# Graph layer: three-layer ELU network with residual normalisation over nodes and edges

A Trainium2 kernel in raw Bass, and a series of changes to it. Each change is traced through the code, then its result is given.

The kernel runs a software pipeline of `STEPS_END` steps over `ITEMS`: dense row blocks, edge groups and one last item. In step `c` the tensor engine issues `layer1` for item `c - 1`, `layer2` for item `c - 3` and `layer3` for item `c - 5`, while the scalar engine computes exponentials and squares and the vector engine forms the ELU outputs, the norm and a sort of edge keys spread over steps 1 to 34. The buffers `l1_ps` and `l2_ps` alternate, `z_ps` rotates over three, and `side_ps`, a single PSUM bank, carries transposes and edge sums. The sync queue loads and stores dense rows and the GpSimd queue gathers rows by index. Counting semaphores order all engines, and the tensor, scalar and vector engines each issue a fixed sequence through `run(parts, beside)`.

## The inputs

The reference program's inputs, by name, type and shape:

~~~text
x: float32 [50000, 128]
src: int32 [12500]
dst: int32 [12500]
edge_attr_128: float32 [12500, 128]
L0_gnn_W0: float32 [256, 128]
L0_gnn_b0: float32 [128]
L0_gnn_W2: float32 [128, 128]
L0_gnn_b2: float32 [128]
L0_gnn_W3: float32 [128, 128]
L0_gnn_b3: float32 [128]
~~~

## The kernel

This version passes the check below. Parts that the changes do not touch are left out, as marked.

~~~python
from contextlib import ExitStack
import concourse.bass as bass
from concourse import mybir
ALU = mybir.AluOpType
ACT = mybir.ActivationFunctionType
AX_X = mybir.AxisListType.X
F32 = mybir.dt.float32
BF16 = mybir.dt.bfloat16
I32 = mybir.dt.int32
P = 128
J = 4
EPS = 1e-5
SKIP = 65536.0
ID_BITS = 14
KEY_MASK = 65535
SIGN = 31
TOP = 2 ** 30
PAD = 2.0 ** 127
def gnn_resnorm(nc, x, src, attr, W0, b0, W2, b2, W3, b3, x_items, pairs, word_rows, key_rows, out):
    N, F = x.shape
    E = src.shape[0]
    EP = 125
    EC = E // EP
    assert F == P and E == EP * EC and EC % J == 0 and EC <= P
    assert N <= KEY_MASK and N < SKIP and E <= 2 ** ID_BITS and E < P * P
    ROWS = J * P
    COLS = J * EP
    ND = -(-N // ROWS)
    NE = EC // J
    WORD_ROWS = -(-E // P)
    ROW_BITS = 9
    assert ROWS == 1 << ROW_BITS
    SLOTS = 4
    SUM_SLOTS = 3
    X_SLOTS = 5
    KEY_SLOTS = 3
    AHEAD = 3
    Z = 3
    H = 3
    X = 7
    ROOT_SLOTS = 2
    DENSE_BETWEEN = 2
    ITEMS = [("dense", d) for d in range(ND - DENSE_BETWEEN * (NE - 1))]
    for g in range(NE):
        ITEMS.append(("edge", g))
        if g < NE - 1:
            ITEMS += [("dense", len(ITEMS) - g - 1 + n) for n in range(DENSE_BETWEEN)]
    LAST = len(ITEMS)
    ITEMS.append(("last", 0))
    NI = len(ITEMS)
    DENSE_AT = [c for c in range(NI) if ITEMS[c][0] == "dense"]
    EDGE_AT = [c for c in range(NI) if ITEMS[c][0] == "edge"]
    assert [ITEMS[c][1] for c in DENSE_AT] == list(range(ND)) and [ITEMS[c][1] for c in EDGE_AT] == list(range(NE))
    ALONE = 6
    ROOTS = [(c, c + 1) for c in range(0, NI - ALONE, 2)] + [(c,) for c in range(NI - ALONE, NI)]
    ROOT_OF = [r for r in range(len(ROOTS)) for c in ROOTS[r]]
    assert [c for items in ROOTS for c in items] == list(range(NI))
    LOG = 7
    def distances(k, low, high):
        return [1 << b for b in reversed(range(k)) if low <= b < high]
    first = sum(([("flip", k - 1, 0)] * (k > 1) + [("compare", k, d) for d in distances(k, 0, LOG)]
                 for k in range(1, LOG + 1)), [])
    GROUP = 4
    GROUPS = [first[n:n + GROUP] for n in range(0, len(first), GROUP)]
    TURNED = []
    for k in range(LOG + 1, 2 * LOG + 1):
        for run_of in ([("flip", k - 1, 0)] + [("compare", k, d >> LOG) for d in distances(k, LOG, 2 * LOG)],
                       [("take", k, 0)] + [("compare", k, d) for d in distances(k, 0, LOG)]):
            TURNED.append(len(GROUPS))
            half = len(run_of) if len(run_of) <= GROUP else -(-len(run_of) // 2)
            GROUPS += [run_of[n:n + half] for n in range(0, len(run_of), half)]
    DONE = [1]
    for group in GROUPS:
        DONE.append(DONE[-1] + len(group))
    NET_AT = [1]
    for group in GROUPS:
        NET_AT.append((NET_AT[-1] + len(group)) % 2)
    OUT_STEP = [c + 7 if len(ROOTS[ROOT_OF[c]]) == 2 else c + 6 for c in range(NI)]
    SORT_AT = 1
    KEY_AT = SORT_AT + len(GROUPS)
    PAIR_X = {3 + 13 * g // 8: g for g in range(NE)}
    PAIR_ATTR = {2 + 13 * g // 8: g for g in range(NE)}
    SUM_LEAD = 2
    SUM_AT = [EDGE_AT[g] - SUM_LEAD - (g == NE - 1) for g in range(NE)]
    SUMS = {SUM_AT[g]: g for g in range(NE)}
    END_AT = SUM_AT[-1] + 1
    STEPS_END = NI + 7
    FUSED_FROM = 10
    WARM_UP = 6
    PROMPT = min(d for d in range(ND) if OUT_STEP[DENSE_AT[d]] > DENSE_AT[ND - 1 - AHEAD])
    assert max(PAIR_X) + 4 < min(SUMS) and KEY_AT + 6 < min(SUMS)
    assert SUM_AT[-1] > EDGE_AT[-2] - 1 and END_AT + 2 == EDGE_AT[-1] and EDGE_AT[-1] + 1 == LAST
    with ExitStack() as ctx:
        def sb(name, shape, dt=F32):
            return ctx.enter_context(nc.sbuf_tensor(name, shape, dt))
        def psum(name):
            return ctx.enter_context(nc.psum_tensor(name, [P, J * P], F32))
        def sem(name):
            return ctx.enter_context(nc.semaphore(name))
        side_ps = psum("side_ps")
        l1_ps = [psum(f"l1_ps{k}") for k in range(2)]
        l2_ps = [psum(f"l2_ps{k}") for k in range(2)]
        z_ps = [psum(f"z_ps{k}") for k in range(Z)]
        w0x = sb("w0x", [P, P])
        w0e = sb("w0e", [P, P])
        w2 = sb("w2", [P, P])
        w3 = sb("w3", [P, P])
        w3c = sb("w3c", [P, P])
        b_in = sb("b_in", [P, 3])
        w3_sum = sb("w3_sum", [P, 1])
        w3_mean = sb("w3_mean", [P, 1])
        minus_one = sb("minus_one", [P, 1])
        bias_x = sb("bias_x", [P, 1])
        bias1 = sb("bias1", [P, 1])
        neg_b0 = sb("neg_b0", [P, 1])
        b0_plus = sb("b0_plus", [P, 1])
        neg_bias1 = sb("neg_bias1", [P, 1])
        bias2 = sb("bias2", [P, 1])
        neg_bias2 = sb("neg_bias2", [P, 1])
        bias_rest = sb("bias_rest", [P, 1])
        bias_low = sb("bias_low", [P, 1], BF16)
        bias_parts = sb("bias_parts", [P, 3])
        bias_rows = sb("bias_rows", [P, P], BF16)
        ones_row = sb("ones_row", [P, J * P], BF16)
        eps = sb("eps", [P, 1])
        diff_i = sb("diff_i", [P, P], I32)
        diff = sb("diff", [P, P])
        prow_i = sb("prow_i", [P, 1], I32)
        prow_f = sb("prow_f", [P, 1])
        ident = sb("ident", [P, P])
        center = sb("center", [P, P])
        zeros = sb("zeros", [P, P])
        next_row = sb("next_row", [P, P])
        first_row = sb("first_row", [P, P])
        last_row = sb("last_row", [P, P])
        word_i = sb("word_i", [P, P], I32)
# ... lines 137 to 161 left out
        end_mask = sb("end_mask", [P, EC])
        keyB = sb("keyB", [P, KEY_SLOTS, COLS])
        same = sb("same", [P, 2 * J, EP])
        x_early = sb("x_early", [P, SLOTS, J, P])
        pair_edge = sb("pair_edge", [P, EC, 2 * P])
        dense_need = sb("dense_need", [P, EC], I32)
# ... lines 168 to 185 left out
        rstd = sb("rstd", [P, 2, 2 * J])
        o_sb = sb("o_sb", [P, SLOTS, J * P])
        w0x_loaded = sem("w0x_loaded")
        w0e_loaded = sem("w0e_loaded")
# ... lines 190 to 199 left out
        bias_x_ready = sem("bias_x_ready")
        parts_split = sem("parts_split")
        bias_rows_ready = sem("bias_rows_ready")
        bias1_ready = sem("bias1_ready")
        neg_b0_ready = sem("neg_b0_ready")
        below_ready = sem("below_ready")
        net_done = sem("net_done")
        net_turned = sem("net_turned")
        keyA_ready = sem("keyA_ready")
        keys_stored = sem("keys_stored")
        key_ready = sem("key_ready")
        edge_ready = sem("edge_ready")
        words_stored = sem("words_stored")
        words_loaded = sem("words_loaded")
        words_turned = sem("words_turned")
        key_mm = sem("key_mm")
        target_known = sem("target_known")
        target_turned = sem("target_turned")
        target_ready = sem("target_ready")
        ends_ready = sem("ends_ready")
        same_ready = sem("same_ready")
        same_free = sem("same_free")
        sum_ready = sem("sum_ready")
        parts_ready = sem("parts_ready")
        last_ready = sem("last_ready")
        last_turned = sem("last_turned")
        last_sum_ready = sem("last_sum_ready")
        end_sum_mm = sem("end_sum_mm")
        end_sum_ready = sem("end_sum_ready")
        x_end_loaded = sem("x_end_loaded")
        turn_ready = sem("turn_ready")
        xT_ready = sem("xT_ready")
        edge_xT_ready = sem("edge_xT_ready")
        l1_ready = sem("l1_ready")
        exp1_ready = sem("exp1_ready")
        min1_ready = sem("min1_ready")
        h1_ready = sem("h1_ready")
        l2_ready = sem("l2_ready")
        exp2_ready = sem("exp2_ready")
        min2_ready = sem("min2_ready")
        h2_ready = sem("h2_ready")
        z_ready = sem("z_ready")
        ssq_ready = sem("ssq_ready")
        log_ready = sem("log_ready")
        seed_ready = sem("seed_ready")
        newton_step = sem("newton_step")
        rstd_ready = sem("rstd_ready")
        o_ready = sem("o_ready")
        keyB_loaded = [sem(f"keyB_loaded{k}") for k in range(KEY_SLOTS)]
        x_fetched = [sem(f"x_fetched{k}") for k in range(SLOTS)]
        x_paired = [sem(f"x_paired{k}") for k in range(SLOTS)]
        attr_paired = sem("attr_paired")
        pair_got = [sem(f"pair_got{k}") for k in range(SLOTS)]
        dense_out = sem("dense_out")
        x_loaded = [sem(f"x_loaded{k}") for k in range(X_SLOTS)]
        stored = [sem(f"stored{k}") for k in range(SLOTS)]
        scattered = sem("scattered")
        scatter_on = sem("scatter_on")
        def at_least(eng, semaphore, value):
            if value > 0:
                eng.wait_ge(semaphore, value)
        def got(g):
            return 16 * J * (g // SLOTS + 1)
        def is_dense(c):
            return ITEMS[c][0] == "dense"
        def item_in(c):
            return 0 <= c < NI
        def blocks(c):
            return 1 if c == LAST else J
        def rows(c):
            return P if is_dense(c) else EC if c == LAST else EP
        def cols(c):
            return blocks(c) * rows(c)
        def root_cols(r):
            return (P, 2 * J) if len(ROOTS[r]) == 2 else (rows(ROOTS[r][0]), blocks(ROOTS[r][0]))
        def root_at(c):
            return J * ROOTS[ROOT_OF[c]].index(c)
        def fused(s):
            return FUSED_FROM <= s < KEY_AT and s % 2 == 0
        def spared(s):
            return s < KEY_AT and not fused(s)
        def below_count(c):
            return sum(spared(n + 1) for n in range(c + 1))
        def run(parts, beside):
            beside = list(beside)
            for part in parts:
                part()
                if beside:
                    beside.pop(0)()
            for part in beside:
                part()
        block = ctx.enter_context(nc.Block())
        @block.sync
        def _(sp):
            sp.dma_start(src_i[0:EP, :], src.rearrange("(p c) -> p c", p=EP)).then_inc(src_loaded, 16)
            sp.dma_start(w0x[:], W0[0:P, :]).then_inc(w0x_loaded, 16)
            for k, b in enumerate((b0, b2, b3)):
                sp.dma_start(b_in[:, k:k + 1], b.rearrange("(p a) -> p a", a=1)).then_inc(b_loaded, 16)
            def rows_of(ap, d):
                first = N - ROWS if d == ND - 1 else d * ROWS
                return ap[first:first + ROWS, :].rearrange("(p j) f -> p (j f)", p=P)
            def load(d):
                if d >= X_SLOTS:
                    sp.wait_ge(xT_ready, d - X_SLOTS + 1)
                sp.dma_start(x_sb[:, d % X_SLOTS, :], x_items[d * P:(d + 1) * P, :]).then_inc(x_loaded[d % X_SLOTS], 16)
            def store(d):
                sp.wait_ge(o_ready, DENSE_AT[d] + 1)
                if d == ND - 1:
                    sp.wait_ge(stored[(d - 1) % SLOTS], 16 * ((d - 1) // SLOTS + 1))
                sp.dma_start(rows_of(out, d), o_sb[:, d % SLOTS, :]).then_inc(stored[d % SLOTS], 16)
            def confirm(d):
                sp.wait_ge(stored[d % SLOTS], 16 * (d // SLOTS + 1))
                sp.sem_inc(dense_out, 1)
                confirmed[0] = d
            confirmed = [-1]
            def pair_x(g):
                k = g % SLOTS
                sp.wait_ge(x_fetched[k], 16 * J * (g // SLOTS + 1))
                sp.dma_start(pairs.rearrange("(p c) f -> p c f", p=EP)[:, J * g:J * g + J, 0:P],
                             x_early[0:EP, k, :, :]).then_inc(x_paired[k], 16)
            def pair_attr(g):
                last = min(E, ROWS * (g + 1))
                sp.dma_start(pairs[ROWS * g:last, P:2 * P], attr[ROWS * g:last, :]).then_inc(attr_paired, 16)
            def load_keys(g):
                k = g % KEY_SLOTS
                at_least(sp, same_ready, J * (g - KEY_SLOTS + 1))
                sp.dma_start(keyB[:, k, :],
                             key_rows[g * COLS:g * COLS + COLS].rearrange("(a e) -> a e", a=1).to_broadcast([P, COLS]))\
                    .then_inc(keyB_loaded[k], 16)
            for c in range(1, AHEAD):
                load(c)
            sp.dma_start(w0e[:], W0[P:2 * P, :]).then_inc(w0e_loaded, 16)
            for c in range(STEPS_END):
                if c == KEY_AT:
                    sp.wait_ge(net_done, DONE[-1])
                    sp.dma_start(word_rows.rearrange("(c e) -> c e", e=P), net[0:WORD_ROWS, NET_AT[-1], :]).then_inc(words_stored, 16)
                if c == KEY_AT + 1:
                    sp.wait_ge(words_stored, 16)
                    sp.dma_start(words[0:EC, :], word_rows[0:E].rearrange("(c e) -> c e", e=EP)).then_inc(words_loaded, 16)
                if item_in(c) and is_dense(c) and ITEMS[c][1] + AHEAD < ND:
                    load(ITEMS[c][1] + AHEAD)
                if item_in(c - 7) and is_dense(c - 7):
                    d = ITEMS[c - 7][1]
                    store(d)
                    if d >= PROMPT:
                        while confirmed[0] < d:
                            confirm(confirmed[0] + 1)
                    elif d >= 2:
                        confirm(d - 2)
                if c in PAIR_ATTR:
                    pair_attr(PAIR_ATTR[c])
                if c in PAIR_X:
                    pair_x(PAIR_X[c])
                if c == KEY_AT + 3:
                    sp.wait_ge(keyA_ready, 1)
                    sp.dma_start(key_rows.rearrange("(c e) -> c e", e=EP), keyA[0:EC, :]).then_inc(keys_stored, 16)
                if c == KEY_AT + 5:
                    sp.wait_ge(keys_stored, 16)
                    for g in range(KEY_SLOTS):
                        load_keys(g)
                if c in SUMS and SUMS[c] + KEY_SLOTS < NE:
                    load_keys(SUMS[c] + KEY_SLOTS)
        @block.gpsimd
        def _(pool):
# ... lines 364 to 369 left out
            def fetch_x(g):
                k = g % SLOTS
                at_least(pool, x_paired[k], 16 * (g // SLOTS))
                for j in range(J):
                    nc.gpsimd.indirect_dma_start(
                        out=x_early[0:EP, k, j, :], out_offset=None, in_=x[:, :],
                        in_offset=bass.IndirectOffsetOnAxis(ap=src_i[0:EP, J * g + j:J * g + j + 1], axis=0),
                    ).then_inc(x_fetched[k], 16)
            def gather(g):
                k = g % SLOTS
                if g >= SLOTS:
                    pool.wait_ge(pair_got[k], got(g - SLOTS))
                for c in range(J * g, J * g + J):
                    nc.gpsimd.indirect_dma_start(
                        out=pair_edge[0:EP, c, :], out_offset=None, in_=pairs[:, :],
                        in_offset=bass.IndirectOffsetOnAxis(ap=edge_i[0:EP, c:c + 1], axis=0),
                    ).then_inc(pair_got[k], 16)
            def may_scatter(c):
                need = pool.value_load(dense_need[0:1, c:c + 1], min_val=1, max_val=ND)
                pool.wait_ge(dense_out, need)
                pool.sem_inc(scatter_on, 1)
# ... lines 391 to 402 left out
            for g in range(NE):
                fetch_x(g)
            for k in range(SLOTS):
                pool.wait_ge(x_paired[k], 16 * len(range(k, NE, SLOTS)))
            pool.wait_ge(attr_paired, 16 * NE)
            pool.wait_ge(edge_ready, 1)
# ... lines 409 to 426 left out
        def _(pe):
            T = nc.tensor
            def warm_up():
                pe.wait_ge(zeros_made, 1)
                for k in range(WARM_UP):
                    T.matmul(z_ps[2][:, 0:P], zeros[:], zeros[:], start=True, stop=True)
            def bias2_product():
                pe.wait_ge(w2_loaded, 16)
                T.matmul(z_ps[0][:, 0:1], w2[:], minus_one[:], start=True, stop=True).then_inc(setup_mm, 1)
            def bias_x_products():
                pe.wait_ge(b_loaded, 16 * 3)
                pe.wait_ge(w3c_ready, 1)
                T.matmul(z_ps[1][:, 0:1], center[:], b_in[:, 2:3], start=True, stop=False)
                T.matmul(z_ps[1][:, 0:1], w3c[:], minus_one[:], start=False, stop=True).then_inc(setup_mm, 1)
            def bias1_product():
                pe.wait_ge(bias_x_ready, 1)
                T.matmul(z_ps[2][:, 0:1], w0x[:], bias_x[:], start=True, stop=True).then_inc(setup_mm, 1)
            def turn_b0():
                pe.wait_ge(parts_split, 1)
                T.transpose(side_ps[0:3, 3 * P:4 * P], bias_parts[:], ident[:]).then_inc(setup_mm, 1)
            def turn_net(n):
                pe.wait_ge(net_done, DONE[TURNED[n]])
                T.transpose(side_ps[:, (n % 2) * P:(n % 2 + 1) * P], net[:, NET_AT[TURNED[n]], :], ident[:])\
                    .then_inc(net_turned, 1)
            def turn_words():
                pe.wait_ge(words_loaded, 16)
                T.transpose(side_ps[0:EP, P:P + EC], words[0:EC, :], ident[0:EC, 0:EC]).then_inc(words_turned, 1)
            def row_keys():
                pe.wait_ge(keyA_ready, 2)
                T.matmul(side_ps[0:EC, 3 * P:3 * P + 1], next_row[0:EC, 0:EC], end_next[0:EC, :], start=True, stop=True)
                pe.wait_ge(key_ready, 1)
                T.matmul(side_ps[:, 0:EC], first_row[0:EP, :], key[0:EP, :], start=True, stop=True)
                T.matmul(side_ps[:, P:P + EC], last_row[0:EP, :], key[0:EP, :], start=True, stop=True).then_inc(key_mm, 1)
            def turn_target():
                pe.wait_ge(target_known, 1)
                pe.wait_ge(ends_ready, 1)
                T.transpose(side_ps[0:EP, 2 * P:2 * P + EC], target[0:EC, :], ident[0:EC, 0:EC]).then_inc(target_turned, 1)
            def sums(g):
                def some(half):
                    def do():
                        if half == 0:
                            pe.wait_ge(pair_got[g % SLOTS], got(g))
                            at_least(pe, sum_ready, g)
                        for j in range(2 * half, 2 * half + 2):
                            c = J * g + j
                            pe.wait_ge(same_ready, c + 1)
                            T.matmul(side_ps[:, j * EP:(j + 1) * EP], pair_edge[0:EP, c, P:2 * P], same[0:EP, c % (2 * J), :],
                                     start=True, stop=True).then_inc(same_free, 1)
                    return do
                if g == 0:
                    pe.wait_ge(target_ready, 1)
                else:
                    pe.wait_ge(edge_xT_ready, g)
                return [some(0), some(1)]
            def turn_last():
                pe.wait_ge(last_ready, 1)
                T.transpose(side_ps[0:EC, 0:P], lastT[:], ident[:]).then_inc(last_turned, 1)
            def end_sums():
                pe.wait_ge(edge_xT_ready, NE)
                T.matmul(side_ps[:, P:P + EC], last_sum[0:EC, :], end_mask[0:EC, :], start=True, stop=True)\
                    .then_inc(end_sum_mm, 1)
            def add_bias(ps, n, done):
                T.matmul(ps, bias_rows[0:3, :], ones_row[0:3, 0:n], start=False, stop=True).then_inc(done, 1)
            def layer1(s, c):
# ... lines 491 to 502 left out
                if alone:
                    mm.then_inc(l1_ready, 1)
                elif is_dense(c):
                    add_bias(ps, n, l1_ready)
                elif c == LAST:
                    pe.wait_ge(end_sum_ready, 1)
                    T.matmul(ps, w0e[:], end_sumT[:, :], start=False, stop=True).then_inc(l1_ready, 1)
# ... lines 510 to 513 left out
            def turn(c):
# ... lines 515 to 517 left out
                else:
                    pe.wait_ge(pair_got[ITEMS[c][1] % SLOTS], got(ITEMS[c][1]))
                if c == LAST:
                    pe.wait_ge(end_sum_ready, 1)
                elif c == EDGE_AT[-1]:
                    pe.wait_ge(last_sum_ready, 1)
                else:
                    pe.wait_ge(sum_ready, ITEMS[c][1] + 1)
                for j in range(blocks(c)):
                    rows_in = x_end[0:q, :] if c == LAST else pair_edge[0:q, J * ITEMS[c][1] + j, 0:P]
                    mm = T.transpose(side_ps[:, j * q:(j + 1) * q], rows_in, ident[0:q, 0:q])
                mm.then_inc(turn_ready, 1)
            def layer2(c):
                n = cols(c)
                pe.wait_ge(h1_ready, c + 1)
                at_least(pe, h2_ready, c - 1)
                T.matmul(l2_ps[c % 2][:, 0:n], w2[:], h1[:, c % H, 0:n], start=True, stop=True).then_inc(l2_ready, 1)
            def layer3(c):
                q = rows(c)
                pe.wait_ge(h2_ready, c + 1)
                if is_dense(c):
                    pe.wait_ge(xT_ready, ITEMS[c][1] + 1)
                at_least(pe, o_ready, c - Z + 1)
                for j in range(blocks(c)):
                    z = z_ps[c % Z][0:q, j * P:(j + 1) * P]
                    T.matmul(z, xT[:, c % X, j * q:(j + 1) * q], center[:], start=True, stop=False)
                    mm = T.matmul(z, h2[:, c % H, j * q:(j + 1) * q], w3c[:], start=False, stop=True)
                mm.then_inc(z_ready, 1)
            warm_up()
            pe.wait_ge(w0x_loaded, 16)
            for c in range(STEPS_END):
                if c == 7:
                    pe.wait_ge(bias1_ready, 1)
                if c == FUSED_FROM:
                    pe.wait_ge(consts_made, 5)
                    pe.wait_ge(bias_rows_ready, 1)
                if c == EDGE_AT[0]:
                    pe.wait_ge(w0e_loaded, 16)
                parts = []
                if item_in(c - 1):
                    parts.append(lambda: layer1(c, c - 1))
                if item_in(c + 1) and not is_dense(c + 1):
                    parts.append(lambda: turn(c + 1))
                if item_in(c - 3):
                    parts.append(lambda: layer2(c - 3))
                if item_in(c - 5):
                    parts.append(lambda: layer3(c - 5))
                beside = []
                if c == 1:
                    beside = [bias2_product]
                elif c == 2:
                    beside = [bias_x_products, lambda: None, bias1_product]
                elif c - SORT_AT in TURNED:
                    beside = [lambda: None, lambda: None, lambda: turn_net(TURNED.index(c - SORT_AT))]
                elif c == KEY_AT + 2:
                    beside = [lambda: None, lambda: None, turn_words]
                elif c == KEY_AT + 3:
                    beside = [lambda: None, lambda: None, row_keys]
                elif c == KEY_AT + 5:
                    beside = [lambda: None, lambda: None, turn_target]
                elif c in SUMS:
                    beside = sums(SUMS[c])
                elif c == END_AT:
                    beside = [lambda: None, turn_last]
                elif c == EDGE_AT[-1] - 1:
                    beside = [lambda: None, lambda: None, lambda: None, end_sums]
                if c == 7:
                    parts.append(turn_b0)
                run(parts, beside)
        @block.scalar
        def _(act):
            A = nc.scalar
            def copy_sums(g):
                n = COLS
                act.wait_ge(same_free, J * (g + 1))
                at_least(act, l1_ready, EDGE_AT[g - SUM_SLOTS] + 1 if g >= SUM_SLOTS else 0)
                at_least(act, parts_ready, g - SUM_SLOTS + 1)
                A.copy(sumT[:, g % SUM_SLOTS, 0:n], side_ps[:, 0:n]).then_inc(sum_ready, 1)
            def turned(c):
                n = cols(c)
                if is_dense(c):
                    d = ITEMS[c][1]
                    act.wait_ge(x_loaded[d % X_SLOTS], 16 * (d // X_SLOTS + 1))
                    if c == 0:
                        act.wait_ge(bias_x_ready, 1)
                    turned_x = x_sb[:, d % X_SLOTS, :]
                else:
                    act.wait_ge(turn_ready, NE + 1 if c == LAST else ITEMS[c][1] + 1)
                    turned_x = side_ps[:, 0:n]
                A.activation(xT[:, c % X, 0:n], turned_x, ACT.Identity, bias=bias_x[:, 0:1])\
                    .then_inc(xT_ready if is_dense(c) else edge_xT_ready, 1)
            def exp(c, ps, ready, bias, e, done):
                n = cols(c)
                act.wait_ge(ready, c + 1)
                A.activation(e[:, c % 2, 0:n], ps[:, 0:n], ACT.Exp, bias=bias[:, 0:1]).then_inc(done, 1)
            def below(c, ps):
                act.wait_ge(l1_ready, c + 1)
                A.activation(e1[:, c % 2, :], ps[:, :], ACT.Relu, bias=neg_b0[:, 0:1], scale=-1.0).then_inc(below_ready, 1)
            def exp_below(c):
                act.wait_ge(below_ready, below_count(c))
                A.activation(e1[:, c % 2, :], e1[:, c % 2, :], ACT.Exp, scale=-1.0).then_inc(exp1_ready, 1)
            def squares(c):
                q = rows(c)
                b = blocks(c)
                r = ROOT_OF[c]
                at = root_at(c)
                act.wait_ge(z_ready, c + 1)
                if len(ROOTS[r]) == 1:
                    act.wait_ge(rstd_ready, r - ROOT_SLOTS + 1)
                for j in range(b):
                    t = A.activation(sq[0:q, c % 2, j, :], z_ps[c % Z][0:q, j * P:(j + 1) * P], ACT.Square,
                                     scale=float(P) ** -0.5, accum_out=ssq[0:q, r % ROOT_SLOTS, at + j:at + j + 1])
                t.then_inc(ssq_ready, 1)
                if c == ROOTS[r][-1]:
                    q, n = root_cols(r)
                    y = seed[0:q, r % ROOT_SLOTS, 0:n]
# ... lines 634 to 642 left out
            for c in range(STEPS_END):
# ... lines 644 to 647 left out
                if c == EDGE_AT[0] + 1:
                    act.wait_ge(bias1_ready, 1)
                parts = []
                if item_in(c - 1):
                    bias = bias1 if not is_dense(c - 1) else minus_one if fused(c) else b_in
                    if spared(c):
                        parts.append(lambda: below(c - 1, l1_ps[(c - 1) % 2]))
                    else:
                        parts.append(lambda: exp(c - 1, l1_ps[(c - 1) % 2], l1_ready, bias, e1, exp1_ready))
                copies = [] if c == 1 else [0, 1] if c == 2 else [c - 1] if item_in(c - 1) and is_dense(c - 1) else []
                if item_in(c + 1) and not is_dense(c + 1):
                    copies.append(c + 1)
                for n in copies:
                    parts.append(lambda n=n: turned(n))
                if item_in(c - 1) and spared(c):
                    parts.append(lambda: exp_below(c - 1))
                if item_in(c - 3):
                    parts.append(lambda: exp(c - 3, l2_ps[(c - 3) % 2], l2_ready, bias2, e2, exp2_ready))
                if c in SUMS:
                    parts.append(lambda: copy_sums(SUMS[c]))
                if item_in(c - 5):
                    parts.append(lambda: squares(c - 5))
                run(parts, [])
        @block.vector
        def _(dve):
            chain = [0]
            def link(ins):
                chain[0] += 1
                ins.then_inc(dve_chain, 1)
                dve.wait_ge(dve_chain, chain[0])
            V = nc.vector
# ... lines 679 to 689 left out
            def row_constants():
                V.memset(dup[:], 0.0)
                V.tensor_scalar(next_row[:], diff[:], 1.0, None, ALU.is_equal)
                V.tensor_scalar(first_row[:], zeros[:], prow_f[:, 0:1], 0.0, ALU.add, ALU.is_equal)
                V.tensor_scalar(last_row[:], zeros[:], prow_f[:, 0:1], float(EP - 1), ALU.add, ALU.is_equal)
            def center_w3():
                dve.wait_ge(w3_loaded, 16)
                link(V.reduce_sum(w3_sum[:], w3[:], AX_X))
                link(V.tensor_scalar(w3_mean[:], w3_sum[:], 1.0 / P, None, ALU.mult))
                V.tensor_scalar(w3c[:], w3[:], w3_mean[:, 0:1], None, ALU.subtract).then_inc(w3c_ready, 1)
            def make_bias2():
                dve.wait_ge(b_loaded, 16 * 3)
                V.tensor_scalar(neg_b0[:], b_in[:, 0:1], -1.0, None, ALU.mult).then_inc(neg_b0_ready, 1)
                V.tensor_scalar(b0_plus[:], b_in[:, 0:1], 1.0, None, ALU.add)
                dve.wait_ge(setup_mm, 1)
                link(V.tensor_scalar(bias2[:], z_ps[0][:, 0:1], b_in[:, 1:2], None, ALU.add))
                V.tensor_scalar(neg_bias2[:], bias2[:], -1.0, None, ALU.mult).then_inc(bias2_ready, 1)
            def make_bias_x():
                dve.wait_ge(setup_mm, 2)
                V.tensor_copy(bias_x[:], z_ps[1][:, 0:1]).then_inc(bias_x_ready, 1)
# ... lines 710 to 718 left out
            def make_bias1():
                dve.wait_ge(setup_mm, 3)
                link(V.tensor_tensor(bias1[:], b_in[:, 0:1], z_ps[2][:, 0:1], ALU.subtract))
                V.tensor_scalar(neg_bias1[:], bias1[:], -1.0, None, ALU.mult).then_inc(bias1_ready, 1)
            def keep_b0():
                dve.wait_ge(setup_mm, 4)
                V.tensor_copy(bias_rows[0:3, :], side_ps[0:3, 3 * P:4 * P]).then_inc(bias_rows_ready, 1)
# ... lines 726 to 741 left out
            def sort_group(n):
                half = [NET_AT[n]]
                done = [DONE[n]]
                def one(m):
                    op, k, d = GROUPS[n][m]
                    to = net[:, 1 - half[0], :]
                    if m == 0 and n in TURNED:
                        t = TURNED.index(n)
                        dve.wait_ge(net_turned, t + 1)
                        words = side_ps[:, (t % 2) * P:(t % 2 + 1) * P]
# ... lines 752 to 754 left out
                    if op == "compare":
# ... lines 756 to 759 left out
                        done[0] += 1
                    elif op == "flip":
                        mask = flips[:, k if k < LOG else LOG if k == 2 * LOG - 1 else k - LOG, :]
                        V.tensor_tensor(to.bitcast(I32), words.bitcast(I32), mask, ALU.bitwise_xor).then_inc(net_done, 1)
# ... lines 764 to 768 left out
                def some(first, last):
                    def do():
                        for m in range(first, min(last, len(GROUPS[n]))):
                            one(m)
                    return do
# ... lines 774 to 813 left out
            def keep_target():
                dve.wait_ge(target_turned, 1)
                V.tensor_copy(target_i[0:EP, :], side_ps[0:EP, 2 * P:2 * P + EC]).then_inc(target_ready, 1)
            def masks(g):
                def one(j):
                    def do():
                        c = J * g + j
                        if j == 0:
                            dve.wait_ge(keyB_loaded[g % KEY_SLOTS], 16 * (g // KEY_SLOTS + 1))
                        at_least(dve, same_free, c + 1 - 2 * J)
                        V.tensor_scalar(same[0:EP, c % (2 * J), :], keyB[0:EP, g % KEY_SLOTS, EP * j:EP * j + EP],
                                        key[0:EP, c:c + 1], None, ALU.is_equal).then_inc(same_ready, 1)
                    return do
                return [one(j) for j in range(J)]
            def keep_parts(g):
                dve.wait_ge(sum_ready, g + 1)
                spans = sumT[:, g % SUM_SLOTS, :].rearrange("p (j q) -> p j q", q=EP)
                V.tensor_copy(end_parts[:, J * g:J * g + J, :], spans[:, :, 0:EP:EP - 1]).then_inc(parts_ready, 1)
            def last_parts():
                dve.wait_ge(parts_ready, NE)
                V.tensor_copy(lastT[:, EC - 1:EC], end_parts[:, EC - 1:EC, 1])
                link(V.tensor_tensor(tails[:, 1:EC], end_parts[:, 1:EC, 0], goes_on[:, 1:EC], ALU.mult))
                V.tensor_tensor(lastT[:, 0:EC - 1], end_parts[:, 0:EC - 1, 1], tails[:, 1:EC], ALU.add).then_inc(last_ready, 1)
            def keep_last():
                dve.wait_ge(last_turned, 1)
                V.tensor_copy(last_sum[0:EC, :], side_ps[0:EC, 0:P]).then_inc(last_sum_ready, 1)
            def keep_end_sums():
                dve.wait_ge(end_sum_mm, 1)
                V.tensor_copy(end_sumT[:], side_ps[:, P:P + EC]).then_inc(end_sum_ready, 1)
            def elu_above(c, ps):
                dve.wait_ge(exp1_ready, c + 1)
                V.scalar_tensor_tensor(out=h1[:, c % H, :], in0=ps[:, :], scalar=b0_plus[:, 0:1], in1=e1[:, c % 2, :],
                                       op0=ALU.add, op1=ALU.max).then_inc(h1_ready, 1)
# ... lines 847 to 870 left out
            def normalise(c):
# ... lines 872 to 877 left out
                if kind == "dense":
                    at_least(dve, stored[n % SLOTS], 16 * (n // SLOTS))
                    rows_out = o_sb[:, n % SLOTS, :].rearrange("p (j f) -> p j f", j=J)
                elif kind == "edge":
                    rows_out = pair_edge[0:EP, J * n:J * n + J, 0:P]
                else:
                    rows_out = x_end[0:EC, :].rearrange("p (j f) -> p j f", j=1)
                V.tensor_tensor(rows_out, z_ps[c % Z][0:q, 0:b * P].rearrange("p (j f) -> p j f", j=b),
                                rstd[0:q, r % 2, at:at + b].rearrange("p (j a) -> p j a", a=1).to_broadcast([q, b, P]),
                                ALU.mult).then_inc(o_ready, 1)
            constants()
            pack()
            center_w3()
            make_bias2()
            for c in range(STEPS_END):
                def first_layer():
                    if item_in(c - 1):
                        bias, neg_bias = (b_in, neg_b0) if is_dense(c - 1) else (bias1, neg_bias1)
                        if spared(c):
                            elu_above(c - 1, l1_ps[(c - 1) % 2])
                        else:
                            elu(fused(c), c - 1, l1_ps[(c - 1) % 2], bias, neg_bias, e1, exp1_ready, min1_ready, h1, h1_ready)
                def second_layer():
                    if item_in(c - 3):
                        elu(False, c - 3, l2_ps[(c - 3) % 2], bias2, neg_bias2, e2, exp2_ready, min2_ready, h2, h2_ready)
                def scale():
                    if item_in(c - 6) and ROOTS[ROOT_OF[c - 6]][1:] == (c - 6,):
                        root(ROOT_OF[c - 6])
                def output():
                    for n in range(NI):
                        if OUT_STEP[n] == c:
                            if len(ROOTS[ROOT_OF[n]]) == 1:
                                root(ROOT_OF[n])
                            normalise(n)
                beside = []
                if SORT_AT <= c < KEY_AT:
                    beside = [lambda: None, lambda: None] * (c - SORT_AT in TURNED) + sort_group(c - SORT_AT)
                elif c == KEY_AT + 2:
                    beside = [lambda: None, lambda: None, lambda: None, sorted_keys]
                elif c == KEY_AT + 3:
                    beside = [lambda: None, lambda: None, lambda: None, targets]
                elif c == KEY_AT + 5:
                    beside = [lambda: None, lambda: None, lambda: None, keep_target]
                elif c + 1 in SUMS:
                    beside = masks(SUMS[c + 1])
                elif c == END_AT:
                    beside = [last_parts, lambda: None, lambda: None, keep_last]
                elif c == EDGE_AT[-1] - 1:
                    beside = [lambda: None, lambda: None, lambda: None, keep_end_sums]
                parts = [scale, first_layer, output, second_layer]
                if c == 1:
                    parts = [scale, first_layer, make_bias_x, second_layer]
                elif c == 6:
                    parts = [scale, first_layer, split_b0, second_layer]
                elif c == 8:
                    parts = [scale, first_layer, output, second_layer, keep_b0]
                elif c == 4:
                    parts = [scale, first_layer, make_bias1, second_layer]
                elif c == KEY_AT:
                    parts = [scale, first_layer, output, second_layer, row_constants]
                run(parts, beside)
                if c in SUMS:
                    keep_parts(SUMS[c])
_INS = ['x', 'src', 'edge_attr_128', 'L0_gnn_W0', 'L0_gnn_b0', 'L0_gnn_W2', 'L0_gnn_b2', 'L0_gnn_W3', 'L0_gnn_b3']
def kernel(**inputs):
    import numpy as _np
    import concourse.bacc as _bacc
    from concourse import mybir as _mybir
    from concourse.bass_utils import run_bass_kernel_spmd as _run
    nc = _bacc.Bacc("TRN2", target_bir_lowering=False, num_devices=1)
    arrays, args = {}, []
    for name in _INS:
        a = _np.ascontiguousarray(inputs[name])
        arrays[f"in_{name}_dram"] = a
        args.append(nc.dram_tensor(f"in_{name}_dram", a.shape, _mybir.dt.from_np(a.dtype), kind="ExternalInput").ap())
    x_in = inputs['x']
    starts = [min(c * J * P, x_in.shape[0] - J * P) for c in range(-(-x_in.shape[0] // (J * P)))]
    turned = _np.concatenate([x_in[n:n + J * P].reshape(P, J, P).transpose(2, 1, 0).reshape(P, J * P) for n in starts])
    arrays["x_items_dram"] = _np.ascontiguousarray(turned)
    x_items = nc.dram_tensor("x_items_dram", turned.shape, _mybir.dt.from_np(turned.dtype), kind="ExternalInput").ap()
    edges = inputs['src'].shape[0]
    pairs = nc.dram_tensor("pairs_dram", (edges, 2 * P), _mybir.dt.float32, kind="Internal").ap()
    word_rows = nc.dram_tensor("word_rows_dram", (-(-edges // P) * P,), _mybir.dt.float32, kind="Internal").ap()
    key_rows = nc.dram_tensor("key_rows_dram", (edges,), _mybir.dt.float32, kind="Internal").ap()
    out = nc.dram_tensor("out_0_dram", inputs['x'].shape, _mybir.dt.float32, kind="ExternalOutput").ap()
    gnn_resnorm(nc, *args, x_items, pairs, word_rows, key_rows, out)
    r = _run(nc, [arrays], core_ids=[0])
    return r.results[0]["out_0_dram"]
~~~

## The check

Each version is built for the chip and then run in the instruction-level simulator with its race detector on. The run must end, and the outputs must be finite and agree with the reference within bounds. A version can fail by a data race (a PSUM bank conflict among them), a semaphore race, a deadlock, NaN or inf, wrong values, a read of memory that it has not written, or a refusal by the build. The simulator fills memory that was never written with NaN and refuses most reads of bytes that still belong to an earlier tile.

## Change 1, to the kernel above

~~~diff
--- before.py
+++ after.py
@@ -85,7 +85,7 @@
     SUMS = {SUM_AT[g]: g for g in range(NE)}
     END_AT = SUM_AT[-1] + 1
     STEPS_END = NI + 7
-    FUSED_FROM = 10
+    FUSED_FROM = 12
     WARM_UP = 6
     PROMPT = min(d for d in range(ND) if OUT_STEP[DENSE_AT[d]] > DENSE_AT[ND - 1 - AHEAD])
     assert max(PAIR_X) + 4 < min(SUMS) and KEY_AT + 6 < min(SUMS)
@@ -581,7 +581,7 @@
                     beside = [lambda: None, turn_last]
                 elif c == EDGE_AT[-1] - 1:
                     beside = [lambda: None, lambda: None, lambda: None, end_sums]
-                if c == 7:
+                if c == 9:
                     parts.append(turn_b0)
                 run(parts, beside)
         @block.scalar
@@ -929,7 +929,7 @@
                     parts = [scale, first_layer, make_bias_x, second_layer]
                 elif c == 6:
                     parts = [scale, first_layer, split_b0, second_layer]
-                elif c == 8:
+                elif c == 10:
                     parts = [scale, first_layer, output, second_layer, keep_b0]
                 elif c == 4:
                     parts = [scale, first_layer, make_bias1, second_layer]
~~~

The change raises `FUSED_FROM` from 10 to 12 and moves `turn_b0` from step 7 to step 9 and `keep_b0` from step 8 to step 10. Two things are to be checked: whether `turn_b0`, `turn_net` and `keep_b0` stay ordered and disjoint in `side_ps` around step 10, and whether every engine treats step 10 as spared, with `below_ready` and `exp1_ready` counts in agreement.

`turn_b0` writes `side_ps[0:3, 3 * P:4 * P]` at the end of tensor step 9. `turn_net(0)` follows in step 10 into columns 0-127 and `turn_net(1)` in step 11 into columns 128-255. The columns are disjoint, but all of `side_ps` is one 2048-byte bank.

In vector step 10, `run` places group 9, which holds two operations, after `output` and `second_layer`; `keep_b0` is the fifth part, behind both. `turn_net(1)` waits for `net_done` at `DONE[10]` = 37, reached by the second of them. `layer2(8)` and `layer3(6)` ahead of it need nothing later than `output` of step 10. The wait on `bias_rows_ready` now stands at step 12. Nothing orders the write of partitions 0-127 after `keep_b0` reads partitions 0-2. The Trainium skill's PSUM page calls two engines on one bank and quadrant a collision, whatever the bytes.

With `FUSED_FROM` at 12, `spared(10)` is true: `below_count(9)` is 10, and `exp_below` brings `exp1_ready` to the 10 that `elu_above` awaits. The counts agree; the race in `side_ps` remains.

Verdict: it fails with a data race.

Result: the version failed with a data race.

~~~text
PsumBankConflict: PSUM bank conflict (core 0): PE WRITE(side_ps) and the earlier DVE READ(side_ps) both use PSUM bank 0, partitions 0-31, and nothing orders them: the earlier instruction is DVE instruction #145 and engine PE is only synchronized with DVE instructions through #144. Two engines may not access one 2048-byte PSUM bank within the same 32-partition quadrant at the same time, reads included and whether or not their bytes overlap (here partitions 0-2 on DVE and 0-127 on PE): the bank is one single-ported RAM per partition and the hardware does not arbitrate. On trn2 the NEFF runs to completion and NRT reports TRAINIUM_NC_ERROR_TYPE_PSUM_COLLISION (NRT_EXEC_COMPLETED_WITH_ERR, code 1004), a colliding read can return corrupted data and a colliding Activation or DVE write is mostly dropped; measured for every pairing of a PE write, an Activation read or write and a DVE read or write in one block, clean across quadrants and across banks. Order the two with a semaphore wait, or put them on different banks. (neuron-cc's scheduler fences such pairs, in a pass concourse does not run; Tile serializes the accesses to each PSUM bank.)
[cut]
~~~

## Change 2, to the kernel above

~~~diff
--- before.py
+++ after.py
@@ -581,7 +581,7 @@
                     beside = [lambda: None, turn_last]
                 elif c == EDGE_AT[-1] - 1:
                     beside = [lambda: None, lambda: None, lambda: None, end_sums]
-                if c == 7:
+                if c == 9:
                     parts.append(turn_b0)
                 run(parts, beside)
         @block.scalar
@@ -929,7 +929,7 @@
                     parts = [scale, first_layer, make_bias_x, second_layer]
                 elif c == 6:
                     parts = [scale, first_layer, split_b0, second_layer]
-                elif c == 8:
+                elif c == 10:
                     parts = [scale, first_layer, output, second_layer, keep_b0]
                 elif c == 4:
                     parts = [scale, first_layer, make_bias1, second_layer]
~~~

The change moves `turn_b0` from step 7 to step 9 and `keep_b0` from step 8 to step 10, and leaves `FUSED_FROM` at 10. Two things are to be checked: whether `turn_b0` and `turn_net` use separate columns of `side_ps` until `keep_b0` has read, and whether `keep_b0` can raise `bias_rows_ready` without any tensor instruction issued behind the wait at `FUSED_FROM`.

`turn_b0` writes columns 384-511 of `side_ps`, and `turn_net` alternates between columns 0-127 and 128-255. `TURNED[0]` is 9, so `turn_net(0)` is issued in tensor step 10, behind the waits at `c == FUSED_FROM`. No `turn_net` can write before `keep_b0` has read, and this place holds.

Tensor step 10 reaches `pe.wait_ge(bias_rows_ready, 1)` ahead of `layer1(10, 9)`. Only `keep_b0` raises that semaphore, and it is now the fifth part of vector step 10, behind `first_layer` for item 9. `fused(10)` is true, so that part is `elu` with `exp1_ready`, which takes item 9's exponential, the tenth. The scalar engine makes it in `exp(9, ...)`, which waits for `l1_ready` at 10.

The tenth increment of `l1_ready` belongs to `layer1(10, 9)`, behind the tensor engine's wait. The circle is closed: `bias_rows_ready` needs `exp1_ready` 10, that needs `l1_ready` 10, and that needs `bias_rows_ready`. The flip of group 9, also ahead of `keep_b0`, waits on `turn_net(0)` behind the same wait. All three engines stop.

Verdict: it deadlocks.

Result: the version deadlocked.

~~~text
DeadlockException: Deadlock detected!
simulate(): machine quiescent with 29 timeline(s) still parked — deadlock:
  core 0 I-104: parked on SemWait { wait: SyncWait { sync_type: semaphore, id: 159, ant_name: Some("o_ready"), wait_mode: sem_ge_imm, wait_value: Some(4), wait_reg: None }, receive_overhead_ns: 0 }
  core 0 I-2223: parked on SemWait { wait: SyncWait { sync_type: semaphore, id: 114, ant_name: Some("bias_rows_ready"), wait_mode: sem_ge_imm, wait_value: Some(1), wait_reg: None }, receive_overhead_ns: 12 }
  core 0 I-4842: parked on SemWait { wait: SyncWait { sync_type: semaphore, id: 145, ant_name: Some("l1_ready"), wait_mode: sem_ge_imm, wait_value: Some(10), wait_reg: None }, receive_overhead_ns: 8 }
[cut]
~~~

## Change 3, to the kernel above

~~~diff
--- before.py
+++ after.py
@@ -581,7 +581,7 @@
                     beside = [lambda: None, turn_last]
                 elif c == EDGE_AT[-1] - 1:
                     beside = [lambda: None, lambda: None, lambda: None, end_sums]
-                if c == 7:
+                if c == 9:
                     parts.append(turn_b0)
                 run(parts, beside)
         @block.scalar
~~~

The change moves `turn_b0` on the tensor engine from the end of step 7 to the end of step 9, and leaves `keep_b0` at step 8 of the vector engine. Two things are to be checked: whether all tensor work ahead of `turn_b0` needs only signals raised before `keep_b0` waits on `setup_mm`, and whether `bias_rows_ready` is reached for the wait at `FUSED_FROM`.

`keep_b0` is the fifth part of vector step 8 and waits for `setup_mm` at 4. The fourth increment is `turn_b0`, now behind `layer1(9, 8)`, `layer2(6)` and `layer3(4)`. `layer2(6)` waits for `h1_ready` 7 and `h2_ready` 5, raised in vector step 7 by items 6 and 4. `layer3(4)` also waits for `xT_ready` 5, from scalar step 5, and `o_ready` 2. `OUT_STEP[1]` is 8, so the second `o_ready` comes from `output`, the third part of vector step 8.

`layer1` for item 8 reuses `l1_ps[0]`, whose item 6 vector step 7 consumes. `split_b0`, for `parts_split`, sits in vector step 6. Every one of these stands ahead of `keep_b0`, so the tensor engine reaches `turn_b0` while the vector engine is parked.

`turn_b0` completes, `setup_mm` is 4, and `keep_b0` raises `bias_rows_ready` with no further tensor work. The wait at `c == FUSED_FROM` opens step 10 and is met. `turn_net(0)`, the next writer of `side_ps`, is issued behind that wait, so the read of columns 384-511 has finished.

Verdict: it passes the check.

Result: the version passed the check.

## Change 4, on top of change 3

~~~diff
--- before.py
+++ after.py
@@ -567,13 +567,15 @@
                     beside = [bias2_product]
                 elif c == 2:
                     beside = [bias_x_products, lambda: None, bias1_product]
+                elif c == 5:
+                    beside = [lambda: None, turn_b0]
                 elif c - SORT_AT in TURNED:
-                    beside = [lambda: None, lambda: None, lambda: turn_net(TURNED.index(c - SORT_AT))]
+                    beside = [lambda: None, lambda: turn_net(TURNED.index(c - SORT_AT))]
+                elif c == KEY_AT + 1:
+                    beside = [lambda: None, lambda: None, turn_words]
                 elif c == KEY_AT + 2:
-                    beside = [lambda: None, lambda: None, turn_words]
-                elif c == KEY_AT + 3:
                     beside = [lambda: None, lambda: None, row_keys]
-                elif c == KEY_AT + 5:
+                elif c == KEY_AT + 4:
                     beside = [lambda: None, lambda: None, turn_target]
                 elif c in SUMS:
                     beside = sums(SUMS[c])
@@ -581,8 +583,6 @@
                     beside = [lambda: None, turn_last]
                 elif c == EDGE_AT[-1] - 1:
                     beside = [lambda: None, lambda: None, lambda: None, end_sums]
-                if c == 9:
-                    parts.append(turn_b0)
                 run(parts, beside)
         @block.scalar
         def _(act):
~~~

The change issues `turn_b0` within step 5, `turn_net` one slot earlier in its step, and `turn_words`, `row_keys` and `turn_target` one step earlier, all on the tensor engine alone. Two things are to be checked: whether `split_b0` can raise `parts_split` without tensor work issued behind `turn_b0`, and whether `sorted_keys` can raise `key_ready` without tensor work issued behind `row_keys`.

In tensor step 5, `run` issues `layer1(5, 4)`, `layer2(2)`, `turn_b0` and then `layer3(0)`. `turn_b0` starts with `pe.wait_ge(parts_split, 1)`. On the vector engine `split_b0` is the third part of step 6, behind `first_layer` for item 5. `spared(6)` is true, so that part is `elu_above`, which waits for `exp1_ready` at 6.

The sixth increment is `exp_below(5)` in scalar step 6. Scalar step 5 ends with `squares(0)`, which waits for `z_ready` at 1, and that comes from `layer3(0)`, behind `turn_b0`. So `parts_split` needs `exp1_ready` 6, that needs `z_ready` 1, and that needs `parts_split`. The circle is closed. `layer1(6, 5)`, whose `l1_ready` 6 item 5 also needs, stands behind `turn_b0` too.

`row_keys` moves to tensor step `KEY_AT + 2` = 37, behind `layer1(37, 36)`, `layer2(34)` and `layer3(32)`, with `turn_words` in step 36. The vector parts ahead of `sorted_keys` in step 37 use items 36, 34, 31 and 30, served ahead of `row_keys`; those parts need nothing behind it. The tensor engine is already stopped in step 5.

Verdict: it deadlocks.

Result: the version deadlocked.

~~~text
DeadlockException: Deadlock detected!
simulate(): machine quiescent with 32 timeline(s) still parked — deadlock:
  core 0 I-2142: parked on DeviceAcquire { device: Engine { engine: PE, component: WAIT_STAGE }, role: OTHER, parts: DeviceParts { mask: 65535, mode: 0 } }
  core 0 I-2142: parked on SemWait { wait: SyncWait { sync_type: semaphore, id: 113, ant_name: Some("parts_split"), wait_mode: sem_ge_imm, wait_value: Some(1), wait_reg: None }, receive_overhead_ns: 29 }
  core 0 I-2144: parked on DeviceAcquire { device: Engine { engine: PE, component: WAIT_STAGE }, role: OTHER, parts: DeviceParts { mask: 65535, mode: 0 } }
  core 0 I-4777: parked on DeviceAcquire { device: Engine { engine: Activation, component: WAIT_STAGE }, role: OTHER, parts: DeviceParts { mask: 65535, mode: 0 } }
[cut]
~~~
